# A change to a kernel

A Trainium2 kernel in Tile for eight cores. Each change is traced through the code before it is run; then its result is given, and at the end why.

## The inputs

The reference program's inputs, by name, type and shape, before any split over the cores:

~~~text
x: bfloat16 [2, 128, 64, 64]
L0_conv_gn_w: bfloat16 [128]
L0_conv_gn_b: bfloat16 [128]
L0_conv_w_qkv: bfloat16 [384, 128]
L0_conv_b_qkv: bfloat16 [384]
L0_conv_w_proj: bfloat16 [128, 128]
L0_conv_b_proj: bfloat16 [128]
L1_ffn_sigma: bfloat16 [16]
L1_ffn_phi: bfloat16 [4096, 16]
L1_ffn_M_u: bfloat16 [4, 3, 128, 128]
L1_ffn_M_phi_plus: bfloat16 [4, 16, 128, 128]
L1_ffn_M_phi_minus: bfloat16 [4, 16, 128, 128]
L1_ffn_log_weights: bfloat16 [4]
L1_ffn_gumbel: bfloat16 [4]
~~~

## The kernel

This version passes the check below.

~~~python
import numpy as np
import ml_dtypes
import concourse.bass as bass
from concourse import mybir
BF = mybir.dt.bfloat16
F32 = mybir.dt.float32
U32 = mybir.dt.uint32
AF = mybir.ActivationFunctionType
OP = mybir.AluOpType
GROUP = [list(range(8))]
def input_shard_spec():
    return {}
def _tables():
    bf = ml_dtypes.bfloat16
    tb = {}
    dh, h, w = 64, 64, 64
    inv = 1.0 / 10000.0 ** (np.arange(0, dh, 2, dtype=np.float32) / dh)
    fh = np.arange(h, dtype=np.float32)[:, None] * inv[None, :]
    fh_ = np.broadcast_to(fh[:, None, :], (h, w, 32))
    fw_ = np.broadcast_to(fh[None, :, :], (h, w, 32))
    fr = np.concatenate([fh_, fw_], axis=-1).reshape(h * w, dh)
    tb["cs"] = np.stack([np.repeat(t, 2, axis=1).T for t in (np.cos(fr), np.sin(fr))]).astype(bf)
    ident = np.eye(128)
    R = np.zeros((128, 128))
    for j in range(64):
        R[2 * j, 2 * j + 1] = -1
        R[2 * j + 1, 2 * j] = 1
    J = np.zeros((128, 128))
    for p in range(64):
        J[p, 64 + p] = -1
        J[64 + p, p] = 1
    E32 = np.zeros((128, 32))
    I64 = np.zeros((128, 64))
    for q in range(128):
        x = q % 32
        E32[q, 15 - x // 2 + 16 * (x % 2)] = 1
        I64[q, q % 64] = 1
    perm = np.arange(128).reshape(2, 4, 16).transpose(1, 0, 2).reshape(128)
    E16 = np.eye(16)[np.arange(128) % 16]
    tb["mats"] = np.concatenate([ident, R.T, J.T[:, perm], E32, I64, ident[:, perm], E16], axis=1).astype(bf)
    g = np.zeros((128, 128), np.float32)
    for c in range(128):
        g[c, (c // 4) * 4:(c // 4) * 4 + 4] = 0.25 / 8
    tb["gmat"] = g
    f = np.arange(32)
    th = 2 * np.pi * (f[:, None] + 0.5) * np.arange(33)[None, :] / 64
    dft = np.stack([np.cos(th), -np.sin(th)], -1)
    tb["dft"] = np.stack([dft[4 * r:4 * r + 4, :32].transpose(1, 0, 2).reshape(256) for r in range(8)]).astype(bf)
    idf = []
    for r in range(8):
        a = np.stack([np.cos(th), -np.sin(th)], 0)[:, :, 4 * r:4 * r + 4] / 32
        idf.append(np.broadcast_to(a.reshape(1, 2, 1, 128), (4, 2, 16, 128)).reshape(128, 128))
    tb["idft"] = np.stack(idf).astype(np.float32).astype(bf)
    cm = np.zeros((8, 32, 2, 4, 2))
    for r in range(8):
        for half in range(2):
            t = th[4 * r:4 * r + 4, 1:33] if half == 0 else th[4 * r:4 * r + 4, 0:32]
            cm[r, :, half, :, 0] = np.cos(t).T
            cm[r, :, half, :, 1] = -np.sin(t).T
        cm[r, 31, 0] = 0
    tb["cm"] = cm.reshape(8, 32, 16).astype(bf)
    sel = np.zeros((8, 32, 32, 2))
    for r in range(1, 8):
        sel[r, 30, 4 * r - 1, 0] = 1
        sel[r, 31, 4 * r - 1, 1] = 1
    tb["sel"] = sel.reshape(8, 32, 64).astype(bf)
    m = np.zeros((4, 4096))
    for i, fr_ in enumerate((1, 2, 4, 8)):
        m[i, :4096 // fr_] = 1
    tb["mask"] = m.astype(bf)
    return tb
def kernel(tc, ins, outs):
    nc = tc.nc
    out = outs[0]
    tb = {k: nc.inline_tensor(v, name="tb_" + k) for k, v in _tables().items()}
    xin = ins["x"]
    V, S, G, T_, Y = nc.vector, nc.scalar, nc.gpsimd, nc.tensor, nc.sync
    SC = float(1.0 / np.sqrt(32.0))
    pid = nc.sync.partition_id()
    PADF = 128
    DEN_LO, DEN_HI, VAR_LO = 2.0 ** -40, 2.0 ** 60, 1e-3
    dsk = nc.dram_tensor("dsk", [2, PADF + 128 * 128], BF)
    with tc.sbuf_pool(name="cst", bufs=1) as cst, \
         tc.sbuf_pool(name="big", bufs=4) as big, \
         tc.sbuf_pool(name="kvp", bufs=1) as kvp, \
         tc.sbuf_pool(name="wk", bufs=1) as wk, \
         tc.sbuf_pool(name="rot", bufs=2) as rot, \
         tc.sbuf_pool(name="pp", bufs=4) as pp, \
         tc.psum_pool(name="ps", bufs=2) as psS, \
         tc.psum_pool(name="pm", bufs=2) as psM, \
         tc.psum_pool(name="pa", bufs=1) as psA:
        def stile():
            return psS.tile([128, 1024], F32, name="S")
        def pm(shape=None, dt=F32):
            return psM.tile(shape or [128, 512], dt, name="pm")
        pcv = pm
        x_sb, xo_raw = [], []
        mats = cst.tile([128, 624], BF, name="mats")
        gmat = cst.tile([128, 128], F32, name="gmat")
        wq = cst.tile([128, 3, 128], BF, name="wq")
        wp = cst.tile([128, 128], BF, name="wp")
        vecs = cst.tile([128, 6], BF, name="vecs")
        xf = [xin[b].rearrange("c h w -> c (h w)") for b in range(2)]
        xo = [cst.tile([128, 512], BF, name=f"xo{b}") for b in range(2)]
        for b in range(2):
            Y.dma_start(out=xo[b][:], in_=xf[b][:, bass.ds(pid * 512, 512)])
        S.dma_start(out=mats[:], in_=tb["mats"][:, :])
        S.dma_start(out=wq[:], in_=ins["L0_conv_w_qkv"].rearrange("(t o) c -> o t c", o=128))
        S.dma_start(out=gmat[:], in_=tb["gmat"][:, :])
        S.dma_start(out=vecs[:, 0:1], in_=ins["L0_conv_gn_w"].rearrange("(c o) -> c o", o=1))
        S.dma_start(out=vecs[:, 1:2], in_=ins["L0_conv_gn_b"].rearrange("(c o) -> c o", o=1))
        S.dma_start(out=vecs[:, 2:5], in_=ins["L0_conv_b_qkv"].rearrange("(t c) -> c t", c=128))
        x0 = big.tile([128, 4096], BF, name="b8")
        rt = [big.tile([128, 4096], BF, name="b8") for _ in range(2)]
        cs_o = cst.tile([128, 2, 512], BF, name="cs_o")
        Y.dma_start(out=cs_o[:], in_=tb["cs"][:, :, bass.ds(pid * 512, 512)].rearrange("t c n -> c t n"))
        bp = cst.tile([1, 128], BF, name="bp")
        for lo, hi in ((0, 512), (512, 1536), (1536, 2560), (2560, 4096)):
            Y.dma_start(out=x0[:, lo:hi], in_=xf[0][:, lo:hi])
            for i in range(2):
                Y.dma_start(out=rt[i][:, lo:hi], in_=tb["cs"][i, :, lo:hi])
            if lo == 512:
                Y.dma_start(out=wp[:], in_=ins["L0_conv_w_proj"][:, :])
                Y.dma_start(out=bp[:], in_=ins["L0_conv_b_proj"].rearrange("(o c) -> o c", o=1))
        x1 = big.tile([128, 4096], BF, name="b8")
        Y.dma_start(out=x1[:], in_=xf[1])
        x_sb = [x0, x1]
        ident = mats[:, 0:128]
        rT = mats[:, 128:256]
        jT = mats[:, 256:384]
        e32 = mats[:, 384:416]
        i64 = mats[:, 416:480]
        identP = mats[:, 480:608]
        e16 = mats[:, 608:624]
        ones = cst.tile([128, 128], BF, name="ones")
        V.memset(ones[:], 1.0)
        zer = cst.tile([128, 128], BF, name="zer")
        V.memset(zer[:], 0.0)
        cb = cst.tile([128, 4], F32, name="cb")
        V.memset(cb[:, 0:1], 1e-6)
        V.memset(cb[:, 1:2], 1e-5)
        V.memset(cb[:, 2:3], -128.0)
        S.preload_act_table_set("natural_log_exp_and_others")
        wT = cst.tile([128, 6, 128], BF, name="wT")
        bias = cst.tile([128, 4], F32, name="bias")
        p = pm()
        T_.matmul(p[:, 0:256], lhsT=wq[:, 0, :], rhs=mats[:, 0:256], start=True, stop=True)
        T_.matmul(p[:, 256:512], lhsT=wq[:, 1, :], rhs=mats[:, 0:256], start=True, stop=True)
        V.tensor_copy(wT[:, 0:4, :], p[:].rearrange("p (a b) -> p a b", a=4))
        p = pcv()
        T_.matmul(p[:, 0:2], lhsT=rT, rhs=vecs[:, 2:4], start=True, stop=True)
        V.tensor_copy(bias[:, 0:4:2], vecs[:, 2:4])
        V.tensor_copy(bias[:, 1:4:2], p[:, 0:2])
        def late_weights():
            p = pcv()
            T_.matmul(p[:, 0:128], lhsT=wq[:, 2, :], rhs=ident, start=True, stop=True)
            V.tensor_copy(wT[:, 4, :], p[:, 0:128])
            yield
            p = pcv()
            T_.matmul(p[:, 0:128], lhsT=wp[:], rhs=ident, start=True, stop=True)
            V.tensor_copy(wT[:, 5, :], p[:, 0:128])
            yield
            yield
            p = pcv()
            T_.matmul(p[0:1, 0:128], lhsT=vecs[:, 4:5], rhs=wT[:, 5, :], start=True, stop=True)
            V.tensor_tensor(be[:], p[0:1, 0:128], bp[:], op=OP.add)
        be = cst.tile([1, 128], BF, name="be")
        def rsqrt_ln(dst, var, bias_ap, scale=1.0):
            S.activation(out=dst, in_=var, func=AF.Ln, bias=bias_ap, scale=scale)
            S.activation(out=dst, in_=dst, func=AF.Exp, scale=-0.5)
        def gather(dst, src):
            with tc.collective(replica_groups=GROUP, shared_outs=[dst], sems=1) as cc:
                (recv,) = cc.sems
                cc.remote_dma_broadcast_einops(dst, src, remote_sem=recv, repeat="R p f -> S p R f")
                cc.wait_inc(recv, 16, acquire=[dst])
        def gn_stats():
            bs = wk.tile([128, 2, 6], F32, name="bs")
            own = cst.tile([128, 2, 2], F32, name="own")
            every = cst.tile([128, 8, 4], F32, name="every")
            mv = cst.tile([128, 6, 2], F32, name="mv")
            for b in range(2):
                V.bn_stats(bs[:, b, :], xo[b][:])
                V.bn_aggr(own[:, b, :], bs[:, b, :])
                V.scalar_tensor_tensor(own[:, b, 1:2], own[:, b, 0:1], own[:, b, 0:1], own[:, b, 1:2], op0=OP.mult, op1=OP.add)
            gather(every[:], own[:].rearrange("p a b -> p (a b)"))
            V.tensor_reduce(mv[:, 0:2, :].rearrange("p k b -> p b k"), every[:].rearrange("p r (b k) -> p b k r", b=2), axis=mybir.AxisListType.X, op=OP.add)
            p = pm()
            T_.matmul(p[:, 0:4], lhsT=gmat[:], rhs=mv[:, 0:2, :].rearrange("p a b -> p (a b)"), start=True, stop=True)
            V.tensor_copy(mv[:, 0:2, :].rearrange("p a b -> p (a b)"), p[:, 0:4])
            mean, ex2 = mv[:, 0, :], mv[:, 1, :]
            V.tensor_tensor(mv[:, 2, :], mean, mean, op=OP.mult)
            V.tensor_tensor(mv[:, 2, :], mv[:, 2, :], ex2, op=OP.subtract)
            n = 4.0 * 4096.0
            rsqrt_ln(mv[:, 3, :], mv[:, 2, :], cb[:, 0:1], scale=-n / (n - 1.0))
            V.tensor_tensor(mv[:, 4, :], mv[:, 3, :], vecs[:, 0:1].to_broadcast([128, 2]), op=OP.mult)
            V.tensor_tensor(mv[:, 5, :], mean, mv[:, 4, :], op=OP.mult)
            V.tensor_tensor(mv[:, 5, :], mv[:, 5, :], vecs[:, 1:2].to_broadcast([128, 2]), op=OP.subtract)
            for b in range(2):
                stat[b] = (mv[:, 4, b:b + 1], mv[:, 5, b:b + 1])
        def norm_own(b):
            after(V.tensor_scalar(xo[b][:], xo[b][:], stat[b][0], stat[b][1], op0=OP.mult, op1=OP.subtract))
        stat, kvs, qs = {}, {}, {}
        last = [None]
        def after(inst):
            if last[0] is not None:
                tc.add_manual_dep(inst.ins, last[0].ins.name, mybir.DependencyInfo(mybir.DependencyClass.NoSync, mybir.DependencyReason.DATA), reason="order")
        def rope(dst, xsl, wi, bi, cs, sn):
            n = xsl.free_size()
            pk, pr = pm()[:, 0:n], pm()[:, 0:n]
            T_.matmul(pk, lhsT=wT[:, wi, :], rhs=xsl, start=True, stop=True)
            T_.matmul(pr, lhsT=wT[:, wi + 1, :], rhs=xsl, start=True, stop=True)
            t1 = rot.tile([128, 512], BF, name="t1")
            t2 = rot.tile([128, 512], BF, name="t2")
            V.scalar_tensor_tensor(t1[:, 0:n], pk, bias[:, bi:bi + 1], cs, op0=OP.add, op1=OP.mult)
            V.scalar_tensor_tensor(t2[:, 0:n], pr, bias[:, bi + 1:bi + 2], sn, op0=OP.add, op1=OP.mult)
            last[0] = V.tensor_tensor(dst, t1[:, 0:n], t2[:, 0:n], op=OP.add)
        def prep_q(b, lo=0, hi=512):
            if lo == 0:
                qs[b] = wk.tile([128, 512], BF, name=f"q{b}")
                kvs[b] = kvp.tile([128, 2, 4096], BF, name=f"kv{b}")
            rope(qs[b][:, lo:hi], xo[b][:, lo:hi], 0, 0, cs_o[:, 0, lo:hi], cs_o[:, 1, lo:hi])
        def prep_k(b, c, lo=0, hi=512):
            A, nB = stat[b]
            sl = slice(c * 512 + lo, c * 512 + hi)
            xs = x_sb[b][:, sl]
            after(V.tensor_scalar(xs, xs, A, nB, op0=OP.mult, op1=OP.subtract))
            rope(kvs[b][:, 0, sl], xs, 2, 2, rt[0][:, sl], rt[1][:, sl])
        def prep_v(b, c):
            sl = slice(c * 512, (c + 1) * 512)
            pv = pm()
            for i in range(4):
                T_.matmul(pv[:, i * 128:(i + 1) * 128], lhsT=x_sb[b][:, c * 512 + i * 128:c * 512 + (i + 1) * 128], rhs=wT[:, 4, :], start=True, stop=True)
            V.tensor_copy(kvs[b][:, 1, sl], pv[:])
        def ln_stats(src, mv, rs, i0, i1, tag):
            st = wk.tile([128, 4, 6], F32, name=f"ls{tag}")
            for i in range(i0, i1):
                V.bn_stats(st[:, i, :], src[:, i, :])
            for i in range(i0, i1):
                V.bn_aggr(mv[:, i, :], st[:, i, :])
        def ln_apply(src, dst, mv, rs, i0, i1):
            for i in range(i0, i1):
                V.tensor_scalar(dst[:, i, 0:128], src[:, i, :], mv[:, i, 0:1], rs[:, i:i + 1], op0=OP.subtract, op1=OP.mult)
        def transpose_to(dst, src, i0, i1):
            n = (i1 - i0) * 128
            pt = pm([128, n], BF)
            for i in range(i0, i1):
                T_.transpose(pt[:, (i - i0) * 128:(i - i0 + 1) * 128], src[:, i, 0:128], ident)
            V.tensor_copy(dst, pt[:])
        def burst(n):
            p = pm()
            for _ in range(n):
                T_.matmul(p[:, 0:480], lhsT=zer[:], rhs=mats[:, 0:480], start=True, stop=True)
        def warm(acc, n=1):
            for _ in range(n):
                for h in range(4):
                    T_.matmul(acc[32 * h:32 * h + 32, 0:256], lhsT=zer[:, 0:32], rhs=mats[:, 0:256], start=False, stop=False, skip_group_check=True, tile_position=(0, 32 * h))
        def job0(b, half, u, box, mrow=None):
            hp, s0 = u % 2, (u // 2) * 2
            def qk():
                sp = stile()
                for j in range(2):
                    for h2 in range(2):
                        h = 2 * hp + h2
                        T_.matmul(sp[:, h2 * 512 + j * 256:h2 * 512 + j * 256 + 256], lhsT=kvs[b][32 * h:32 * h + 32, 0, (s0 + j) * 128:(s0 + j + 1) * 128], rhs=qs[b][32 * h:32 * h + 32, half * 256:half * 256 + 256], start=True, stop=mrow is None)
                        if mrow is not None:
                            T_.matmul(sp[:, h2 * 512 + j * 256:h2 * 512 + j * 256 + 256], lhsT=ones[32 * h:32 * h + 1, :], rhs=mrow[32 * h:32 * h + 1, 0:256], start=False, stop=True, tile_position=(32 * h, 0))
                box[u] = sp
            def ex():
                P = pp.tile([128, 1024], BF, name="P")
                S.activation(out=P[:], in_=box[u][:], func=AF.Exp, scale=SC)
                box[u] = P
            def av():
                if u == 1:
                    cur[0] = box["acc"] = psA.tile([128, 512], F32, name="acc")
                    T_.matmul(box["acc"][:], lhsT=zer[:, 0:128], rhs=wT[:, 0:4, :].rearrange("p a b -> p (a b)"), start=True, stop=False, skip_group_check=True)
                if hp == 0:
                    return
                acc = box["acc"]
                if busy[0] == 0:
                    warm(acc, 1 if dense[0] else 2)
                for j in range(2):
                    s = s0 + j
                    for dn in range(2):
                        for h in range(4):
                            P = box[u - 1 + h // 2]
                            lh = ones[:, 0:32] if dn else kvs[b][:, 1, s * 128 + 32 * h:s * 128 + 32 * h + 32]
                            T_.matmul(acc[32 * h:32 * h + 32, dn * 256:dn * 256 + 256], lhsT=lh, rhs=P[:, (h % 2) * 512 + j * 256:(h % 2) * 512 + j * 256 + 256], start=False, stop=(s == 31 and dn == 1), skip_group_check=True, tile_position=(0, 32 * h))
                if u == 31:
                    box["o"] = wk.tile([128, 512], F32, name="o0")
                    V.tensor_copy(box["o"][:], acc[:])
            return qk, ex, av
        def post0(b, half, box, res):
            o = box["o"]
            if half == 0:
                res["ok"] = wk.tile([128, 4], F32, name=f"ok{b}")
            ok = res["ok"]
            ck = rot.tile([128, 256], F32, name="t1")
            V.tensor_scalar(ck[:], o[:, 256:512], DEN_LO, DEN_HI, op0=OP.max, op1=OP.min)
            V.tensor_tensor(ck[:], ck[:], o[:, 256:512], op=OP.is_equal)
            V.tensor_reduce(ok[:, half:half + 1], ck[:], axis=mybir.AxisListType.X, op=OP.min)
            yield
            yield
            yield
            S.activation(out=o[:, 256:512], in_=o[:, 256:512], func=AF.Ln)
            S.activation(out=o[:, 256:512], in_=o[:, 256:512], func=AF.Exp, scale=-1.0)
            if busy[0] == 0:
                warm(cur[0], 4)
            yield
            a = wk.tile([128, 256], BF, name="a0")
            V.tensor_tensor(a[:], o[:, 0:256], o[:, 256:512], op=OP.mult)
            yield
            yield
            if half == 0:
                res["t"] = wk.tile([128, 4, 128], F32, name="t")
                res["n1"] = wk.tile([128, 2, 516], BF, name="n1")
                res["mv"] = wk.tile([128, 4, 2], F32, name=f"lma{b}")
                res["rs"] = wk.tile([128, 4], F32, name=f"lra{b}")
                res["n1T"] = wk.tile([128, 512], BF, name="n1T")
                V.memset(res["n1"][:, :, 256:516], 1.0)
            t, mv, rs = res["t"], res["mv"], res["rs"]
            i0, i1 = 2 * half, 2 * half + 2
            pt = pm([128, 2, 128])
            for i in range(2):
                sl = slice(i * 128, (i + 1) * 128)
                xl = slice(half * 256 + i * 128, half * 256 + (i + 1) * 128)
                T_.matmul(pt[:, i, :], lhsT=a[:, sl], rhs=wT[:, 5, :], start=True, stop=False)
                T_.matmul(pt[:, i, :], lhsT=xo[b][:, xl], rhs=ident, start=False, stop=False)
                T_.matmul(pt[:, i, :], lhsT=ones[0:1, :], rhs=be[:], start=False, stop=True)
            V.tensor_copy(t[:, i0:i1, :], pt[:])
            ln_stats(t, mv, rs, i0, i1, f"a{b}")
            yield
            yield
            yield
            rsqrt_ln(rs[:, i0:i1], mv[:, i0:i1, 1], cb[:, 1:2])
            nn = res["n1"][:, half, 256:516].rearrange("p (a b) -> p a b", a=2)
            V.tensor_scalar(nn[:, :, 129], mv[:, i0:i1, 1], VAR_LO, ok[:, half:half + 1], op0=OP.is_ge, op1=OP.mult)
            for i in range(2):
                V.tensor_scalar(nn[:, i, 0:128], t[:, i0 + i, :], mv[:, i0 + i, 0:1], rs[:, i0 + i:i0 + i + 1], op0=OP.subtract, op1=OP.mult)
            yield
            yield
            transpose_to(res["n1"][:, half, 0:256], nn, 0, 2)
            G.tensor_copy(res["n1T"][:, half * 256:half * 256 + 256], res["n1"][:, half, 0:256])
            res[f"a{half}"] = wk.tile([128, 8, 516], BF, name=f"n1all{half}")
            gather(res[f"a{half}"][:], res["n1"][:, half, :])
        def job1(b, u, box, res, mrow=None):
            half, r = u // 8, u % 8
            def qk():
                ps = stile()
                al = res[f"a{half}"]
                for j in range(2):
                    T_.matmul(ps[:, j * 512:(j + 1) * 512], lhsT=al[:, r, j * 128:(j + 1) * 128], rhs=res["n1T"][:], start=True, stop=mrow is None)
                    if mrow is not None:
                        T_.matmul(ps[:, j * 512:(j + 1) * 512], lhsT=ones[0:1, :], rhs=mrow[0:1, :], start=False, stop=True)
                box[u] = ps
            def ex():
                P = pp.tile([128, 1024], BF, name="P")
                S.activation(out=P[:], in_=box[u][:], func=AF.Exp, bias=-128.0 if mrow is None else 0.0)
                box[u] = P
            def av():
                if u == 0:
                    box["acc"] = [psA.tile([128, 3, 129], F32, name="acc" if b else "cv"), pm([128, 129])]
                    T_.matmul(box["acc"][0][:].rearrange("p a b -> p (a b)"), lhsT=zer[:, 0:128], rhs=wT[:, 0:4, :].rearrange("p a b -> p (a b)")[:, 0:387], start=True, stop=False, skip_group_check=True)
                a3, a1 = box["acc"]
                al, P = res[f"a{half}"], box[u]
                for j in range(2):
                    for i in range(4):
                        last = u == 15 and j == 1
                        T_.matmul(a3[:, i, :] if i < 3 else a1[:], lhsT=P[:, j * 512 + i * 128:j * 512 + (i + 1) * 128], rhs=al[:, r, 256 + j * 130:256 + j * 130 + 129], start=(i == 3 and u == 0 and j == 0), stop=(last and i >= 2), skip_group_check=True)
                if u == 15:
                    t1 = wk.tile([128, 4, 128], F32, name="t1f")
                    rr = wk.tile([128, 4], F32, name="r1")
                    V.reciprocal(rr[:, 0:3], a3[:, :, 128])
                    V.reciprocal(rr[:, 3:4], a1[:, 128:129])
                    for i in range(4):
                        src = a3[:, i, 0:128] if i < 3 else a1[:, 0:128]
                        V.scalar_tensor_tensor(t1[:, i, :], src, rr[:, i:i + 1], res["t"][:, i, :], op0=OP.mult, op1=OP.add)
                    box["t1"] = t1
            return qk, ex, av
        okp = cst.tile([128, 4], F32, name="okp")
        okf = cst.tile([1, 1], U32, name="okf")
        def agree():
            okb = rot.tile([128, 1], BF, name="okb")
            V.tensor_reduce(okb[:], okp[:], axis=mybir.AxisListType.X, op=OP.min)
            p = pm()
            T_.matmul(p[0:1, 0:1], lhsT=okb[:], rhs=ones[:, 0:1], start=True, stop=True)
            V.tensor_scalar(okf[:], p[0:1, 0:1], 127.5, None, op0=OP.is_lt)
        def max0(b, half):
            mc = wk.tile([128, 2, 4, 8], F32, name="mO")
            mb = wk.tile([128, 2, 4], BF, name="U")
            for i in range(2):
                for h in range(4):
                    for c in range(8):
                        p = pm()
                        T_.matmul(p[:], lhsT=qs[b][32 * h:32 * h + 32, half * 256 + i * 128:half * 256 + i * 128 + 128], rhs=kvs[b][32 * h:32 * h + 32, 0, c * 512:(c + 1) * 512], start=True, stop=True)
                        V.tensor_reduce(mc[:, i, h, c:c + 1], p[:], axis=mybir.AxisListType.X, op=OP.max)
            V.tensor_reduce(mb[:], mc[:], axis=mybir.AxisListType.X, op=OP.max)
            row = rot.tile([128, 512], BF, name="t2")
            V.memset(row[:], 0.0)
            for h in range(4):
                p = pm()
                for i in range(2):
                    T_.matmul(p[32 * h:32 * h + 1, i * 128:(i + 1) * 128], lhsT=mb[:, i, h:h + 1], rhs=ident, start=True, stop=True, tile_position=(0, 32 * h))
                V.tensor_scalar(row[32 * h:32 * h + 1, 0:256], p[32 * h:32 * h + 1, 0:256], -1.0, None, op0=OP.mult)
            return row
        def max1(res):
            mc = wk.tile([128, 4, 8], F32, name="mO")
            mb = wk.tile([128, 4], BF, name="U")
            for i in range(4):
                for c in range(8):
                    p = pm()
                    for half in range(2):
                        T_.matmul(p[:, half * 256:half * 256 + 256], lhsT=res["n1T"][:, i * 128:(i + 1) * 128], rhs=res[f"a{half}"][:, c, 0:256], start=True, stop=True)
                    V.tensor_reduce(mc[:, i, c:c + 1], p[:], axis=mybir.AxisListType.X, op=OP.max)
            V.tensor_reduce(mb[:], mc[:], axis=mybir.AxisListType.X, op=OP.max)
            row = rot.tile([128, 512], BF, name="t2")
            p = pm()
            for i in range(4):
                T_.matmul(p[0:1, i * 128:(i + 1) * 128], lhsT=mb[:, i:i + 1], rhs=ident, start=True, stop=True)
            V.tensor_scalar(row[0:1, :], p[0:1, :], -1.0, None, op0=OP.mult)
            return row
        def guarded():
            def run(js):
                for j in js:
                    for part in j:
                        part()
            Y.dma_start(out=xo[0][:], in_=xf[0][:, bass.ds(pid * 512, 512)])
            Y.dma_start(out=xo[1][:], in_=xf[1][:, bass.ds(pid * 512, 512)])
            for b in range(2):
                x_sb[b] = big.tile([128, 4096], BF, name="b8")
                Y.dma_start(out=x_sb[b][:], in_=xf[b])
                for i in range(2):
                    rt[i] = big.tile([128, 4096], BF, name="b8")
                    Y.dma_start(out=rt[i][:], in_=tb["cs"][i])
                norm_own(b)
                prep_q(b)
                for c in range(8):
                    prep_k(b, c)
                    prep_v(b, c)
                res = {}
                for half in range(2):
                    row, box = max0(b, half), {}
                    run([job0(b, half, s, box, row) for s in range(32)])
                    drain(post0(b, half, box, res))
                row, box = max1(res), {}
                run([job1(b, u, box, res, row) for u in range(16)])
                drain(post1(b, box, res))
                drain(stu(b, res, True))
        def post1(b, box, res):
            t1 = box["t1"]
            mv = wk.tile([128, 4, 2], F32, name="lmb")
            rs = wk.tile([128, 4], F32, name="lrb")
            ln_stats(t1, mv, rs, 0, 4, "b")
            yield
            yield
            yield
            rsqrt_ln(rs[:], mv[:, :, 1], cb[:, 1:2])
            n2 = wk.tile([128, 4, 128], BF, name="n2")
            ln_apply(t1, n2, mv, rs, 0, 4)
            res["aN2"] = wk.tile([128, 8, 512], BF, name="aN2")
            gather(res["aN2"][:], n2[:].rearrange("p a b -> p (a b)"))
            for half in range(2):
                al = res[f"a{half}"][:, :, 256:516].rearrange("p r (a c) -> p r a c", a=2)[:, :, :, 129]
                V.tensor_reduce(okp[:, 2 * b + half:2 * b + half + 1], al, axis=mybir.AxisListType.XY, op=OP.min)
            t1b = wk.tile([128, 4, 128], BF, name="t1b")
            G.tensor_copy(t1b[:], t1[:])
            yield
            yield
            res["t1T"] = wk.tile([128, 512], BF, name="t1T")
            transpose_to(res["t1T"][:], t1b, 0, 4)
            res["n2T"] = wk.tile([128, 514], BF, name="n2T")
            transpose_to(res["n2T"][:, 2:514], n2, 0, 4)
        spc, tmat = [], []
        def stu_prep():
            lg = cst.tile([1, 8], F32, name="lg")
            lb = cst.tile([1, 8], BF, name="lb")
            mx = cst.tile([1, 8], F32, name="mx")
            mi = cst.tile([1, 8], U32, name="mi")
            Y.dma_start(out=lb[:, 0:4], in_=ins["L1_ffn_log_weights"].rearrange("(o c) -> o c", o=1))
            Y.dma_start(out=lb[:, 4:8], in_=ins["L1_ffn_gumbel"].rearrange("(o c) -> o c", o=1))
            ph = big.tile([32, 128, 16], BF, name="b8")
            Y.dma_start(out=ph[:], in_=ins["L1_ffn_phi"].rearrange("(m r) k -> m r k", m=32))
            sg = cst.tile([32, 16], BF, name="sg")
            sgf = cst.tile([32, 16], F32, name="sgf")
            Y.dma_start(out=sg[:], in_=ins["L1_ffn_sigma"].rearrange("(o k) -> o k", o=1).to_broadcast([32, 16]))
            V.memset(lg[:], -3.0e38)
            after(V.tensor_tensor(lg[:, 0:4], lb[:, 0:4], lb[:, 4:8], op=OP.add))
            V.max_with_indices(mx[:], mi[:], lg[:])
            idx = nc.sync.value_load(mi[0:1, 0:1], min_val=0, max_val=3)
            mp = big.tile([128, 16, 128], BF, name="b8")
            mm = big.tile([128, 16, 128], BF, name="b8")
            Y.dma_start(out=mp[:], in_=ins["L1_ffn_M_phi_plus"][bass.ds(idx, 1)].rearrange("a k d e -> d (a k) e"))
            Y.dma_start(out=mm[:], in_=ins["L1_ffn_M_phi_minus"][bass.ds(idx, 1)].rearrange("a k d e -> d (a k) e"))
            mu = cst.tile([128, 3, 128], BF, name="mu")
            Y.dma_start(out=mu[:], in_=ins["L1_ffn_M_u"][bass.ds(idx, 1)].rearrange("a k d e -> d (a k) e"))
            mk = cst.tile([128, 512], BF, name="mk")
            msrc = tb["mask"][bass.ds(idx, 1), bass.ds(pid * 512, 512)]
            Y.dma_start(out=mk[:], in_=msrc.to_broadcast([128, 512]))
            W = cst.tile([128, 16, 2, 128], BF, name="W")
            spc.extend([W, mu, mk])
            G.tensor_tensor(W[:, :, 0, :], mp[:], mm[:], op=OP.add)
            G.tensor_tensor(W[:, :, 1, :], mp[:], mm[:], op=OP.subtract)
            for _ in range(6):
                yield
            S.activation(out=sgf[:], in_=sg[:], func=AF.Ln)
            S.activation(out=sgf[:], in_=sgf[:], func=AF.Exp, scale=0.25)
            V.tensor_tensor(ph[:], ph[:], sgf[:].unsqueeze(1).to_broadcast([32, 128, 16]), op=OP.mult)
            cm = cst.tile([32, 16], BF, name="cm")
            Y.dma_start(out=cm[:], in_=tb["cm"][bass.ds(pid, 1)].rearrange("a m n -> (a m) n"))
            ext = big.tile([16, 2, 16, 64], BF, name="b8")
            for _ in range(10):
                yield
            for ch in range(4):
                yield
                p = pm()
                T_.matmul(p[0:16, :], lhsT=cm[:], rhs=ph[:, ch * 32:(ch + 1) * 32, :].rearrange("m r k -> m (r k)"), start=True, stop=True)
                for eo in range(2):
                    V.tensor_copy(ext[:, eo, :, ch * 16:(ch + 1) * 16], p[0:16, :].rearrange("p (i two k) -> p two k i", two=2, k=16)[:, eo])
            for eo in range(2):
                for half in range(2):
                    dst = bass.AP(dsk, eo * (PADF + 16384) + PADF + half * 64, [[2048, 8], [128, 16], [1, 64]])
                    Y.dma_start(out=dst, in_=ext[8 * half:8 * half + 8, eo, :, :])
            zpad = bass.AP(dsk, 0, [[PADF + 16384, 2], [1, PADF]])
            Y.dma_start(out=zpad, in_=zer[0:2, 0:PADF])
            Tt = cst.tile([128, 2, 4, 16, 2, 64], BF, name="Tt")
            for f in range(4):
                for slot in range(2):
                    tmp = big.tile([128, 2, 16, 128], BF, name="b8")
                    for par in range(2):
                        eo = slot if par == 0 else 1 - slot
                        sh = 1 if (par == 1 and slot == 0) else 0
                        src = bass.AP(dsk, eo * (PADF + 16384) + PADF + f * 4096 - sh - 63, [[1, 64], [1, 4096]])
                        Y.dma_start(out=tmp[64 * par:64 * par + 64].rearrange("p a b c -> p (a b c)"), in_=src)
                    V.tensor_copy(Tt[:, slot, f].rearrange("p k c x -> p c k x"), tmp[:, :, :, 64:128])
            spc.append(Tt)
        def tr_prep():
            dc = cst.tile([128, 256], BF, name="dc")
            Y.dma_start(out=dc[:], in_=tb["dft"][bass.ds(pid, 1), :].to_broadcast([128, 256]))
            D = cst.tile([128, 32, 258], BF, name="D")
            for j in range(32):
                G.tensor_tensor(D[:, j, 0:256].rearrange("p (f x) -> p f x", x=32), e32.unsqueeze(1).to_broadcast([128, 8, 32]), dc[:, 8 * j:8 * j + 8].unsqueeze(2).to_broadcast([128, 8, 32]), op=OP.mult)
            Y.dma_start(out=D[96:128, :, 256:258], in_=tb["sel"][bass.ds(pid, 1)].rearrange("a q (j x) -> (a q) j x", x=2))
            ic = cst.tile([128, 128], BF, name="ic")
            Y.dma_start(out=ic[:], in_=tb["idft"][bass.ds(pid, 1)].rearrange("a c n -> (a c) n"))
            I = cst.tile([128, 128, 16], BF, name="I")
            for j in range(4):
                G.tensor_tensor(I[:, 32 * j:32 * j + 32, :], e16.unsqueeze(1).to_broadcast([128, 32, 16]), ic[:, 32 * j:32 * j + 32].unsqueeze(2).to_broadcast([128, 32, 16]), op=OP.mult)
            tmat.extend([D, I])
        def stu(b, res, tail):
            (W, mu, mk, Tt), (D, I) = spc, tmat
            t1T, n2T, aN2 = res["t1T"], res["n2T"], res["aN2"]
            ev = [0]
            def evac(dst, src):
                ev[0] += 1
                if (tail or mode[0]) and ev[0] % 2 == 0:
                    S.activation(out=dst, in_=src, func=AF.Copy)
                else:
                    V.tensor_copy(dst, src)
            U = wk.tile([128, 8, 2, 4, 16], BF, name="U")
            def dft(groups, tiles):
                for j in range(32):
                    for g, pt in zip(groups, tiles):
                        n = 258 if g == 3 else 256
                        T_.matmul(pt[:, 0:n], lhsT=aN2[32 * g:32 * g + 32, j // 4, (j % 4) * 128:(j % 4 + 1) * 128], rhs=D[32 * g:32 * g + 32, j, 0:n], start=(j == 0), stop=(j == 31), tile_position=(32 * g, 0))
                    if j % 4 == 3 and j < 31:
                        yield "hold"
                for g, pt in zip(groups, tiles):
                    evac(U[:, :, :, 3 - g, :], pt[:, 0:256].rearrange("p (f e x) -> p f e x", f=8, e=2))
                    if g == 3:
                        V.tensor_copy(n2T[:, 0:2], pt[:, 256:258])
                yield
            if tail:
                sa, sb = stile(), stile()
                yield from dft((0, 1, 2, 3), (sa[:, 0:512], sa[:, 512:1024], sb[:, 0:512], sb[:, 512:1024]))
            else:
                yield from dft((0, 1), (pm(), pm()))
                yield from dft((2, 3), (pm(), pm()))
                yield
            mO = wk.tile([128, 4, 2, 128], BF, name="mO")
            aO = kvp.tile([128, 4, 8, 256], BF, name=f"kv{b}")
            zt = {}
            def proj2(f, st):
                c, kk = st // 4, (st % 4) * 2
                kh, k0 = kk // 4, (kk % 4) * 2
                if c == 0 and kk % 4 == 0:
                    zt[f, kh] = big.tile([128, 8, 2, 2, 128], BF, name="b8")
                z = zt[f, kh]
                wide = (tail and (f > 0 or st % 3 < 2)) or (not tail and mode[0])
                if wide:
                    sp = stile()
                    ps = [sp[:, 0:512], sp[:, 512:1024]]
                else:
                    ps = [pm()[:], pm()[:]]
                for u in range(2):
                    k = 2 * (kk + u)
                    T_.matmul(ps[u][0:64, :], lhsT=U[:, 2 * f + c, 0, :, :].rearrange("p a b -> p (a b)"), rhs=W[:, k:k + 2, 0:2, :], start=True, stop=True, tile_position=(0, 0))
                    T_.matmul(ps[u][64:128, :], lhsT=U[:, 2 * f + c, 1, :, :].rearrange("p a b -> p (a b)"), rhs=W[:, k:k + 2, ::-1, :], start=True, stop=True, tile_position=(0, 64))
                if wide:
                    evac(z[:, k0:k0 + 4, :, c, :], sp[:].rearrange("p (k s e) -> p k s e", k=4, s=2))
                else:
                    for u in range(2):
                        evac(z[:, k0 + 2 * u:k0 + 2 * u + 2, :, c, :], ps[u].rearrange("p (k s e) -> p k s e", k=2, s=2))
            accs = {}
            def conv4(f, st):
                slot, k4 = st // 4, (st % 4) * 4
                if st == 0:
                    accs[f] = psA.tile([128, 2, 2, 128], F32, name="cv")
                for k in range(k4, k4 + 4):
                    for c in range(2):
                        T_.matmul(accs[f][64 * c:64 * c + 64, slot, :, :], lhsT=Tt[:, slot, f, k, c, :], rhs=zt[f, k // 8][:, k % 8, slot, :, :], start=(k == 0), stop=(k == 15), tile_position=(0, 64 * c))
                if st == 7:
                    ab = rot.tile([128, 2, 2, 128], BF, name="ab")
                    evac(ab[:], accs[f][:])
                    accs[f] = ab
            def comb(f):
                po = pm([128, 2, 128])
                T_.matmul(po[:], lhsT=identP, rhs=accs[f][:, :, 0, :], start=True, stop=False)
                T_.matmul(po[:], lhsT=jT, rhs=accs[f][:, :, 1, :], start=False, stop=True)
                V.tensor_copy(mO[:, f, :, :], po[:])
                gather(aO[:, f], mO[:, f].rearrange("p b c -> p (b c)"))
            for f in range(5):
                for st in range(8):
                    busy[0] = f
                    if f < 4:
                        proj2(f, st)
                    if f > 0:
                        conv4(f - 1, st)
                    if st == 1 and f > 1:
                        comb(f - 2)
                    yield
            comb(3)
            yield "park"
            acc = psA.tile([128, 4, 64, 2], F32, name="cv")
            for i in range(3):
                T_.matmul(acc[:].rearrange("p a b c -> p (a b c)"), lhsT=mu[:, i, :], rhs=n2T[:, 2 - i:514 - i], start=(i == 0), stop=False, skip_group_check=True)
            sy = [stile(), stile()]
            for f in range(4):
                for r in range(8):
                    fg, ct = 4 * r + f, r % 2
                    for g in range(4):
                        T_.matmul(sy[g // 2][64 * ct:64 * ct + 64, (g % 2) * 512:(g % 2) * 512 + 256], lhsT=I[32 * g:32 * g + 32, 4 * fg:4 * fg + 4, :].rearrange("p a b -> p (a b)"), rhs=aO[32 * g:32 * g + 32, f, r, :], start=(f == 0 and r < 2), stop=(f == 3 and r >= 6), tile_position=(32 * g, 64 * ct), skip_group_check=True)
                yield
            ys = [wk.tile([128, 2, 256], BF, name=f"ys{h}") for h in range(2)]
            V.tensor_copy(ys[0][:], sy[0][:].rearrange("p (a b) -> p a b", a=2)[:, :, 0:256])
            S.activation(out=ys[1][:], in_=sy[1][:].rearrange("p (a b) -> p a b", a=2)[:, :, 0:256], func=AF.Copy)
            yield
            for g in range(4):
                for slot in range(2):
                    T_.matmul(acc[:, :, 16 * g:16 * g + 16, slot], lhsT=ys[g // 2][:, g % 2, slot * 128:slot * 128 + 128], rhs=i64, start=False, stop=(g == 3 and slot == 1), skip_group_check=True)
            ao = wk.tile([128, 2, 8, 256], BF, name="n1all0")
            def finish(half):
                sl = slice(256 * half, 256 * half + 256)
                o = wk.tile([128, 256], BF, name=f"oT{half}")
                V.tensor_tensor(o[:], acc[:, 2 * half:2 * half + 2].rearrange("p a b c -> p (a b c)"), mk[:, sl], op=OP.mult)
                V.tensor_tensor(o[:], o[:], t1T[:, sl], op=OP.add)
                gather(ao[:, half], o[:])
                Y.dma_start(out=out[b].rearrange("c (r q) w -> c r (q w)", r=8)[:, :, sl], in_=ao[:, half])
            finish(0)
            finish(1)
        def drain(g):
            for _ in g:
                pass
        mode = [0]
        busy = [0]
        dense = [0]
        cur = [None]
        res = [{}, {}]
        box0 = {(b, h): {} for b in range(2) for h in range(2)}
        box1 = [{}, {}]
        jobs, at = [], {}
        def add(js):
            i = len(jobs)
            jobs.extend(js)
            return i
        def when(i, g):
            at.setdefault(i, []).append(g)
        def units(*fs):
            for f in fs:
                f()
                yield
        add([job0(0, 0, s, box0[0, 0]) for s in range(32)])
        def noop():
            pass
        at[22] = []
        for n in (1, 2, 3, 4, 5, 6, 7, 8, 9):
            when(n, units(lambda: warm(box0[0, 0]["acc"], 2)))
        when(26, units(lambda: prep_q(0, 256, 512)))
        for c in range(1, 8):
            when(max(0, 4 * c - 6), units(lambda c=c: prep_k(0, c), noop, lambda c=c: prep_v(0, c)))
        i = add([job0(0, 1, s, box0[0, 1]) for s in range(32)])
        when(i, lambda: post0(0, 0, box0[0, 0], res[0]))
        when(i + 42, stu_prep)
        when(i + 6, units(lambda: norm_own(1), noop, lambda: prep_q(1)))
        for c in range(8):
            when(i + 10 + 4 * c, units(lambda c=c: prep_k(1, c), noop, lambda c=c: prep_v(1, c)))
        i = add([job0(1, 0, s, box0[1, 0]) for s in range(16)])
        when(i, lambda: post0(0, 1, box0[0, 1], res[0]))
        add([job1(0, u, box1[0], res[0]) for u in range(16)])
        i = add([job0(1, 0, s, box0[1, 0]) for s in range(16, 32)])
        when(i, lambda: post1(0, box1[0], res[0]))
        i = add([job0(1, 1, s, box0[1, 1]) for s in range(32)])
        when(i, lambda: post0(1, 0, box0[1, 0], res[1]))
        FILL = i - 6
        n0 = len(jobs)
        jobs1 = [job1(1, u, box1[1], res[1]) for u in range(16)]
        fill, act, hold = None, [], False
        with tc.manual_schedule(engines={mybir.EngineType.PE, mybir.EngineType.Activation}):
            burst(6)
            gn_stats()
            norm_own(0)
            burst(6)
            prep_q(0, 0, 256)
            prep_k(0, 0, 0, 256)
            jobs[0][0]()
            jobs[1][0]()
            lw = late_weights()
            prep_k(0, 0, 256, 512)
            next(lw)
            prep_v(0, 0)
            tr_prep()
            at[22].append(lw)
            def step(i):
                nonlocal fill, act, hold
                dense[0] = 8 <= i < 26 or 42 <= i < 72
                for g in at.get(i, []):
                    act.append(g() if callable(g) else g)
                if not hold:
                    for g in list(act):
                        try:
                            next(g)
                        except StopIteration:
                            act.remove(g)
                if fill is not None:
                    try:
                        hold = next(fill) == "hold"
                    except StopIteration:
                        fill, hold = None, False
            for i in range(n0):
                if i == FILL:
                    fill = stu(0, res[0], False)
                jobs[i][1]()
                if i + 2 < n0:
                    jobs[i + 2][0]()
                jobs[i][2]()
                step(i)
            parked, last_phase = False, False
            def filler(n):
                nonlocal fill, hold, parked
                while fill is not None and not (parked and not last_phase) and (n > 0 or hold):
                    n -= 1
                    try:
                        got = next(fill)
                        hold = got == "hold"
                        parked = got == "park"
                    except StopIteration:
                        fill, hold = None, False
            mode[0] = 1
            filler(0)
            while act:
                step(-1)
            for _ in post0(1, 1, box0[1, 1], res[1]):
                filler(1)
            filler(2)
            mode[0] = 0
            jobs1[0][0]()
            jobs1[1][0]()
            for i in range(16):
                jobs1[i][1]()
                if i + 2 < 16:
                    jobs1[i + 2][0]()
                jobs1[i][2]()
            mode[0] = 1
            last_phase = True
            g = post1(1, box1[1], res[1])
            for _ in range(5):
                next(g)
                filler(1)
            n = [0]
            while fill is not None:
                n[0] += 1
                filler(1)
            print("left", n[0])
            drain(g)
            agree()
            drain(stu(1, res[1], True))
        flag = nc.values_load(okf[0:1, 0:1], min_val=0, max_val=1)
        with tc.If(flag > 0):
            guarded()
~~~

## The check

Each version is built for the chip and then run in the instruction-level simulator with its race detector on. The run must end, and the outputs must be finite and agree with the reference within bounds. A version can fail by a data race, a semaphore race, a deadlock, NaN or inf, wrong values, a read of memory that it has not written, or a refusal by the build. The simulator fills memory that was never written with NaN and refuses most reads of bytes that still belong to an earlier tile. Tile gives a tile its slot at its first write; tiles of one tag take their slots in the order in which the code first writes them, while other ready work may be reordered; a deadlock over slots is found when the kernel is built. The race detector takes semaphore waits and drains, with what follows from them, as order. Queue order serves between TensorE's matmuls and transposes, except in the row-tile case below; on another engine it does not order a compute instruction's write after an earlier compute instruction's read, whatever the distance. It also counts as data races, when nothing orders them, two engines on one PSUM bank and 32-partition quadrant, reads included; two matmuls from different row tiles of one tiling mode into one bank and quadrant; and two Pool instructions in which different Q7 cores both read or both write the same 16 partitions, the cores being counted from each operand's start partition. A wait on an engine's compute instruction covers its earlier compute instructions. Most reads of SBUF or PSUM bytes last written under another tensor's name are refused, padding included.

## Change 1, to the kernel above

~~~diff
--- before.py
+++ after.py
@@ -465,9 +465,9 @@
             G.tensor_copy(t1b[:], t1[:])
             yield
             yield
-            res["t1T"] = wk.tile([128, 512], BF, name="t1T")
+            res["t1T"] = wk.tile([128, 512], BF, name=f"t1T{b}")
             transpose_to(res["t1T"][:], t1b, 0, 4)
-            res["n2T"] = wk.tile([128, 514], BF, name="n2T")
+            res["n2T"] = wk.tile([128, 514], BF, name=f"n2T{b}")
             transpose_to(res["n2T"][:, 2:514], n2, 0, 4)
         spc, tmat = [], []
         def stu_prep():
@@ -584,7 +584,7 @@
                 if c == 0 and kk % 4 == 0:
                     zt[f, kh] = big.tile([128, 8, 2, 2, 128], BF, name="b8")
                 z = zt[f, kh]
-                wide = (tail and (f > 0 or st % 3 < 2)) or (not tail and mode[0])
+                wide = (tail and not narrow[0] and (f > 0 or st % 3 < 2)) or (not tail and mode[0])
                 if wide:
                     sp = stile()
                     ps = [sp[:, 0:512], sp[:, 512:1024]]
@@ -662,6 +662,7 @@
         mode = [0]
         busy = [0]
         dense = [0]
+        narrow = [0]
         cur = [None]
         res = [{}, {}]
         box0 = {(b, h): {} for b in range(2) for h in range(2)}
@@ -759,7 +760,6 @@
                 step(-1)
             for _ in post0(1, 1, box0[1, 1], res[1]):
                 filler(1)
-            filler(2)
             mode[0] = 0
             jobs1[0][0]()
             jobs1[1][0]()
@@ -769,19 +769,24 @@
                     jobs1[i + 2][0]()
                 jobs1[i][2]()
             mode[0] = 1
-            last_phase = True
             g = post1(1, box1[1], res[1])
             for _ in range(5):
                 next(g)
                 filler(1)
-            n = [0]
+            while not parked:
+                filler(1)
+            drain(g)
+            tail = stu(1, res[1], True)
+            for _ in range(8):
+                next(tail)
+            last_phase = True
+            narrow[0] = 1
             while fill is not None:
-                n[0] += 1
                 filler(1)
-            print("left", n[0])
-            drain(g)
+                next(tail)
+            narrow[0] = 0
             agree()
-            drain(stu(1, res[1], True))
+            drain(tail)
         flag = nc.values_load(okf[0:1, 0:1], min_val=0, max_val=1)
         with tc.If(flag > 0):
             guarded()
~~~

### Trace

**Step 1. The diff, hunk by hunk.**
- `post1`: the `wk` tags `t1T` and `n2T` (one slot each) become `t1T0/t1T1` and `n2T0/n2T1`.
- `proj2`: `wide` gains `not narrow[0]`, which picks between tag `S` (two 2-bank slots) and tag `pm` (two 1-bank slots).
- `narrow = [0]` is added beside the other flags.
- `filler(2)` after `post0(1, 1)` is removed.
- The end is reordered: `stu(0)` runs to `"park"`, `post1(1)` is drained, `stu(1)` takes 8 trips, the rest of `stu(0)` alternates with `stu(1)`, then `agree()` and `drain(tail)`. Among those affected are `cv`, `S`, `pm`, `U`, `mO`, `b8`, `n1all0`, `ys*` and `oT*`.

**Step 2. Space.** The added slots are 1024 B and 1028 B (1056 padded), 2080 B per partition. Sums: `cst` about 74208, `big` 32768, `kvp` 32768, `wk` about 48448 before the change, `rot` 6208, `pp` 8192; together about 202592, then 204672. The Trainium skill's SBUF page leaves about 208 KiB, or 212992 B, so roughly 8 KiB remain. PSUM has no new tag: `S` 4 banks, `pm` 2, `acc` 1, `cv` 1, eight in all.

**Step 3. Does the count of fill trips still meet `"park"` where the code needs it?** Jobs number 32+32+16+16+16+32 = 144, the last block starts at 112, so `FILL` = 106. Trips 106 to 143 give 38 calls of `next(fill)`. For `stu(0)` the dft yields 8+8+1 = 17, the loop 5×8 = 40, and the 58th yield is `"park"`. Could `step`, which ignores `parked`, run past it? `post0(1,0)`, appended at 112, gets a trip at 114 and then trips 122 to 132, after the holds end, so `act` is empty at 143 and `while act` adds nothing. 38 is far short of 58.

`post0(1,1)` yields 3+1+2+3+2 = 11 times, giving 49: 17 plus 32, so f=3, st=7 has just ended. The removed two calls would have been f=4, st 0 and 1. Five fillers in the `post1` loop give 54. `while not parked: filler(1)` runs four more, and the 58th sets `parked = got == "park"`. The loop ends.

**Step 4. What is open over `jobs1` now?** At trip 49, `conv4(2, 7)` has evacuated `cv`. Both `zt[3, 0]` and `zt[3, 1]` wait in `b8` for `conv4(3)`, and nothing in `jobs1` takes `b8`. `job1(1)` uses tag `acc` (`"acc" if b else "cv"`), one `pm` slot for `a1`, and `S`. The fill holds no `pm` or `S` tile between loop trips. `comb(2)` moves behind `jobs1`; its `mO` and `aO` (`kv0`) bytes are not touched by it.

**Step 5. Draining `post1(1)` before the end of `stu(0)`.** The drain writes `t1T` and `n2T` while `stu(0)` still needs its own: `rhs=n2T[:, 2 - i:514 - i]` and `t1T[:, sl]` come after the park. With one slot this would be a cycle; the names `f"t1T{b}"` and `f"n2T{b}"` separate them. `stu(1)` looks up `res["t1T"], res["n2T"], res["aN2"]` at its first `next(tail)`, which follows `drain(g)`, so all keys exist. `aN2` stays one slot: `post1(1)` gathers into it on its fourth trip, and `stu(0)` last read its tile in the dft, 16 trips in. The two columns `n2T[:, 0:2]` of b=1 are written by `V.tensor_copy(n2T[:, 0:2], pt[:, 256:258])` inside the tail's dft, before its `mu` matmuls.

**Step 6. The eight tail trips.** In the tail dft, yields fall at j = 3, 7, 11, 15, 19, 23, 27: seven. The eighth `next` finishes j=31, evacuates all four groups and stops at the closing `yield`. So `sa` and `sb` have all their reads issued before the fill asks for `sy`. `U` is rewritten here; the last reader for b=0 was `proj2(3, 7)`, trip 49.

**Step 7. The alternation.** After park, `stu(0)` takes six calls: f=0 (with `acc` and both `sy`), f=1, f=2, f=3 with its yield, the `ys` copies, then the end with `StopIteration` and `fill = None`. The first call passes the filler guard since `last_phase` is True. The tail moves six trips: f=0, st 0 to 5.

Does the tail ask for `S` while `sy` holds both slots? All of st 0 to 5 run with `narrow[0] = 1`, so `ps = [pm()[:], pm()[:]]`. That path evacuates both tiles in the same trip. Nothing in the fill takes `pm` after park, so two slots suffice. St 6 and 7 are wide after `narrow[0] = 0`, when the `ys` copies have been emitted and `sy` can be released.

Does the tail ask for `cv`? `conv4` begins at f=1, trip 9 of its loop; `acc` of `stu(0)` has its last read in `finish(1)` at the sixth call. In code order `cv` goes conv4(3) of b=0, `acc`, conv4(0) of b=1. PE and Activation are in manual order, and in PE's order the matmuls that each releaser reads stand ahead of the waiter.

**Step 8. Other single slots.**
- `mO`: `comb(3)` of b=0 gathers before park; the tail first writes it at f=2, st=1.
- `b8`: `zt[0,0]` and `zt[0,1]` of the tail are two of four slots, and those of b=0 have had their last `conv4` read.
- `n1all0`: `ao` of b=0 follows `jobs1` and the `okp` reduces in `post1(1)`, which are already emitted; `ao` of b=1 follows the first output DMA.
- `aO` is `kv0` against `kv1`, and `kvs[1]` was last read in `job0(1, 1)`.
- `ys*` and `oT*` for b=1 come long after `finish` for b=0.

**Step 9. PSUM and array tiles.** Between the accumulating `acc` and `sy` matmuls come tail matmuls into `pm` banks only. The PSUM page says a `first_mm` clears only its own bank and quadrants, so the open sums keep their bits. In `sy` each row group g has its own bank; the narrow `proj2` uses column tiles 0 and 64 in one bank, which are different quadrants of the same rows. In these matmuls no bank receives two row tiles.

**Step 10. `agree()` and `guarded()`.** All four `okp` columns are written by then, and `agree()` sits between whole tail trips, so one `pm` slot is free to it. `narrow` is zero when `guarded` runs `stu(b, res, True)`, and that path writes its own `t1T{b}` and `n2T{b}`. Every core emits the gathers in the same static order.

**Step 11. Weighing.** No place followed leads to a failure. The riskiest new access is `stu(0)` writing `sy` and `acc` while `stu(1)` is under way. It is closed by the dft's evacuations at the eighth trip, by `not narrow[0]` for `S`, and by `conv4` starting only at f=1 for `cv`. What stays uncertain is the collective's slot handling, whose lines are not printed. The forecast is a pass.

Verdict before the run: it passes the check (chance of passing: 88 in 100).

### Result

The version passed the check.

## Why change 1 passed

A near version deadlocked:

~~~text
concourse.bass_interp.DeadlockException: Deadlock detected!
Tile S_4631 (needed by I-4632, InstMatmult from kernel.py::595) is waiting for a slot of tag 'S' (without tag= or offset=, a tile's tag is its name) of pool 'ps' (bufs=2); all of that tag's slots are held by S_4594, S_4595.
If the tiles on a line above must be live at the same time, raise bufs= for their tag or give some of them another tag.
Core 0, ins I-4633, InstMatmult from kernel.py::596 deadlocked waiting for instruction I-4632, InstMatmult from kernel.py::595 to start in instruction I-4633
[cut]
~~~

From that version to this one:

~~~diff
--- before.py
+++ after.py
@@ -585,5 +585,5 @@
                     zt[f, kh] = big.tile([128, 8, 2, 2, 128], BF, name="b8")
                 z = zt[f, kh]
-                wide = (tail and (f > 0 or st % 3 < 2)) or (not tail and mode[0])
+                wide = (tail and not narrow[0] and (f > 0 or st % 3 < 2)) or (not tail and mode[0])
                 if wide:
                     sp = stile()
@@ -663,4 +663,5 @@
         busy = [0]
         dense = [0]
+        narrow = [0]
         cur = [None]
         res = [{}, {}]
@@ -780,7 +781,9 @@
                 next(tail)
             last_phase = True
+            narrow[0] = 1
             while fill is not None:
                 filler(1)
                 next(tail)
+            narrow[0] = 0
             agree()
             drain(tail)
~~~

The easiest place to break is the alternating loop. The first `filler(1)` after the park makes `stu(0)` execute `sy = [stile(), stile()]`, and both slots of tag `S` stay held until the `ys` copies, the fifth of its six calls. Over the loop, `next(tail)` runs `stu(1)`'s `proj2` at f=0, st 0 to 5; st 0 to 3 of these come before the `ys` copies.

With `narrow[0] = 1`, `wide` is false there. Those trips use `ps = [pm()[:], pm()[:]]` and evacuate both tiles at once, and `stu(0)` takes no `pm` tile after the park. The flag is cleared after the loop; the wide st 6 and 7 then follow the `ys` copies in code order.

The near version lacks only the flag. At st=0, `st % 3 < 2` makes `proj2` call `stile()`: `S_4631` waits while `S_4594` and `S_4595` hold the tag. By the numbering these are the `sy` pair: the 32 `sy` matmuls of the first call and the tiles `mO`, `aO` and `zt` exactly fill the 35 numbers between. The matmuls that finish `sy`, and so the `ys` copies, stand later in PE's manual order, behind the waiting `I-4632`.

The rule comes from the code (`manual_schedule`, `bufs=2`) and the message: a tile wanting a slot must not precede, in a manually ordered queue, the work that frees it. It is a build-time matter; nothing reached a chip.

The trace in hindsight. Step 7 decided it: it asked whether the tail wants `S` while `sy` holds both slots, and closed the question with `narrow[0] = 1` and the same-trip evacuation on `pm`. The near version's message shows that very wait at the tail's st=0.

Recounted: 38 fill trips, then 49, 54 and 58 at the park; six calls after it; 204672 B of SBUF, roughly 8 KiB below the limit. All agree. Step 5's "With one slot this would be a cycle" stays untested: no run shown has that version, and the VectorE copies that would wait for the slot are not in `manual_schedule`, so other ready work could pass them.

Step 11 left the collective's slot handling open as unprinted; the result settles that doubt for this schedule in the simulator. Nothing was run on a chip.

To carry over. When two generators that share a pool tag are interleaved on a manually ordered engine, list for each trip which slots one holds open across its yields and which the other asks for in the same trips.
